# A change to a kernel

A Trainium2 kernel in raw Bass. Each change is traced through the code before it is run; then its result is given, and at the end why.

## The inputs

From the reference program:

~~~python
kernel_name = 'mk_flamingo_gated_d1_seqx_r2_54b98f'
~~~

The reference program's inputs, by name, type and shape:

~~~text
x: float32 [32, 256, 512]
ctx_1024: float32 [32, 256, 512]
g_xattn: float32 [1]
g_ffn: float32 [1]
L0_xattn_Wq: float32 [512, 512]
L0_xattn_bq: float32 [512]
L0_xattn_Wk: float32 [512, 512]
L0_xattn_bk: float32 [512]
L0_xattn_Wv: float32 [512, 512]
L0_xattn_bv: float32 [512]
L0_xattn_Wo: float32 [512, 512]
L0_xattn_bo: float32 [512]
L0_ffn_clip_x: float32 [1]
L0_ffn_clip_down: float32 [1]
L0_ffn_w_gate: float32 [1408, 512]
L0_ffn_w_up: float32 [1408, 512]
L0_ffn_w_down: float32 [512, 1408]
~~~

## The kernel

This version passes the check below. Parts that the changes do not touch are left out, as marked.

~~~python
from contextlib import ExitStack
import concourse.bass as bass
# ... lines 3 to 8 stand in the diff
AX_X = mybir.AxisListType.X
RMAX = bass.bass_isa.ReduceOp.max
P = 128
WS = 16.0
# ... lines 13 to 18 stand in the diff
    B, S, D = x.shape
    I = w_gate.shape[0]
    H = 16
    DK = D // H
    G = 2 * S
    NG = B * S // G
    NT = G // P
    KC = D // P
    HPC = P // DK
    IC = I // P
    KH = S // P
    NU = H * 2 // 2
# ... lines 31 to 37 stand in the diff
    h_dram = nc.dram_tensor("h_spill", [NG, P, IC * G], F32, kind="Internal").ap()
    es = ExitStack()
    with es:
        sem_names = {}
        def sem(name):
            return es.enter_context(nc.semaphore(name))
        def alloc(stack, name, shape, dt):
            return stack.enter_context(nc.sbuf_tensor(name, shape, dt))
        id32 = alloc(es, "id32", [P, P], F32)
        id16 = alloc(es, "id16", [P, P], F16)
        idb = alloc(es, "idb", [P, P], BF16)
        ones32 = alloc(es, "ones32", [P, P], F32)
# ... lines 50 to 52 left out
        small = alloc(es, "small", [P, 64], F32)
        def col(k):
            return small[:, k:k + 1]
        (GX, GF, CX, CD, TGX, TGX256, TGF, M1, M1A, SIGX, SIGD, SX, INVX, M2, M2A, SH, INVH,
         CDN, EX, ED, EX1, ED1, S1, S2) = range(24)
        p1 = ExitStack()
        xbuf = alloc(p1, "xbuf", [P, NT, D], F32)
        cbuf = alloc(p1, "cbuf", [P, NT, D], F32)
        xh = alloc(p1, "xh", [P, NT, D], F16)
        xl = alloc(p1, "xl", [P, NT, D], F16)
        ch = alloc(p1, "ch", [P, NT, D], F16)
        cl = alloc(p1, "cl", [P, NT, D], F16)
# ... lines 65 to 74 stand in the diff
        rs = alloc(p1, "rs", [P, 2, S], F32)
        oh = alloc(p1, "oh", [P, KC, G], F16)
        ol = alloc(p1, "ol", [P, KC, G], F16)
        xres = alloc(p1, "xres", [P, NT, D], F32)
        ndev = alloc(p1, "ndev", [P, NT, D], F32)
        tgbo = alloc(p1, "tgbo", [P, D], F32)
        bvb = alloc(p1, "bvb", [P, D], F32)
        bqk = alloc(p1, "bqk", [P, 2, KC], F32)
        bst = alloc(p1, "bst", [P, NT, 6], F32)
        mv = alloc(p1, "mv", [P, NT, 2], F32)
        rstd = alloc(p1, "rstd", [P, NT], F32)
        bst2 = alloc(p1, "bst2", [P, NT, 6], F32)
        mv2 = alloc(p1, "mv2", [P, NT, 2], F32)
        r2 = alloc(p1, "r2", [P, NT], F32)
# ... lines 89 to 95 stand in the diff
        p1.close()
        p2 = ExitStack()
        wgT = alloc(p2, "wgT", [P, KC, I], BF16)
        wuT = alloc(p2, "wuT", [P, KC, I], BF16)
        wdT = alloc(p2, "wdT", [P, IC, D], BF16)
        wsc = alloc(p2, "wsc", [P, 3, IC], F32)
        winv = alloc(p2, "winv", [P, 3, IC], F32)
        gsc = alloc(p2, "gsc", [P, 2, IC], F32)
        diag = alloc(p2, "diag", [P, KC, P], F32)
# ... lines 105 to 108 left out
        xqT = alloc(p2, "xqT", [P, 2, KC, G], BF16)
        sil = alloc(p2, "sil", [P, 2, G], F32)
        hb = alloc(p2, "hb", [P, 2, IC * G], F32)
        hq = alloc(p2, "hq", [P, 2, IC * G], BF16)
        y = alloc(p2, "y", [P, 2, NT, D], F32)
        p2.close()
        pbs = [es.enter_context(nc.psum_tensor(f"bank{n}", [P, 512], F32)) for n in range(4, 8)]
        spair = [es.enter_context(nc.psum_tensor(f"spair{n}", [P, 2, 512], F32)) for n in range(2)]
        obank = pbs[0]
        pj = pbs[1:4]
        waits_passed = sem("waits_passed")
        ident_zero = sem("ident_zero")
        ident_ready = sem("ident_ready")
        small_in = sem("small_in")
        bias_in = sem("bias_in")
# ... lines 124 to 130 stand in the diff
        w_ready = sem("w_ready")
        x_in = sem("x_in")
        c_in = sem("c_in")
        x_stats = sem("x_stats")
# ... lines 135 to 142 stand in the diff
        x_lo = sem("x_lo")
        c_hi = sem("c_hi")
        c_lo = sem("c_lo")
        turned = sem("turned")
        xT_ready = sem("xT_ready")
        qk_mm = sem("qk_mm")
        qk_hi = sem("qk_hi")
        qk_lo = sem("qk_lo")
        stacked = [sem(f"stacked{c}") for c in range(KC)]
# ... lines 152 to 171 left out
        x1_mv = sem("x1_mv")
        x1_rstd = sem("x1_rstd")
# ... lines 174 to 188 left out
        sig_exp = sem("sig_exp")
# ... lines 190 to 215 left out
        def wait(eng, sem, value, alone=False):
            if isinstance(value, int):
                if value > 0:
                    eng.wait_ge(sem, value)
                return
            eng.wait_ge(sem, value)
# ... lines 222 to 227 stand in the diff
        ffn_half = [0, 1, 0]
        def ffn_view(m):
            nt = IC if m < 2 else KC
            return (hb[:, ffn_half[m], :].rearrange("p (t d) -> p t d", t=nt),
# ... lines 232 to 237 stand in the diff
            sp.dma_start(small[:, CD:CD + 1], clip_down.partition_broadcast(P)).then_inc(small_in, 16)
            sp.dma_start(bqk[:, 0, :], bq.rearrange("(c p) -> p c", p=P), allow_slow_non_contiguous=True).then_inc(bias_in, 16)
# ... lines 240 to 249 stand in the diff
                sp.dma_start(xbuf[:, :, :], xg[n]).then_inc(x_in, 16)
            def load_c(n):
                wait(sp, c_hi, n, alone=True)
                wait(sp, c_lo, n, alone=True)
                sp.dma_start(cbuf[:, :, :], cg[n]).then_inc(c_in, 16)
            def stack(i, j, c):
                wait(sp, qk_hi, i * 8 + 2 * c + 2, alone=True)
# ... lines 257 to 271 stand in the diff
                wait(sp, x1_dev, j * NT, alone=True)
                sp.dma_start(xres[:, :, :], xg[j]).then_inc(res_in, 16)
# ... lines 274 to 290 stand in the diff
                for c in range(KC):
                    stack(i, j, c)
                    if c == 1 and nxt is not None:
                        load_x(nxt)
                        load_c(nxt)
                store_x1(j)
# ... lines 297 to 312 left out
            def store_h(n, par):
                wait(sp, h_done, (n + 1) * IC, alone=True)
# ... lines 315 to 317 left out
            with sp.Fori(0, NG // 2 - 1) as i:
                for par in range(2):
                    wait(sp, f_top, 2 * i + par + 1, alone=True)
# ... lines 321 to 331 left out
            def store_y(n, r, par):
                wait(sp, y_ready, (n + 1) * NT, alone=True)
                sp.dma_start(og[n], y[:, par, :, :]).then_inc(y_out[par], 16)
            with sp.Fori(0, NG // 2 - 1) as i:
                for par in range(2):
                    wait(sp, ht_done, 2 * i + par + 1, alone=True)
# ... lines 338 to 345 left out
        def _(pool):
# ... lines 347 to 351 left out
                pool.affine_select(out=t[:, :], in_=t[:, :], compare_op=ALU.not_equal, fill=1.0, base=0,
                                   pattern=[[-1, P]], channel_multiplier=1).then_inc(ident_ready, 1)
            def low_parts(n):
                wait(pool, x_hi, n + 1)
                wait(pool, turned, n * 8)
                pool.tensor_tensor(xl[:, :, :], xbuf[:, :, :], xh[:, :, :], ALU.subtract).then_inc(x_lo, 1)
# ... lines 358 to 376 stand in the diff
                c, b = g // 2, g % 2
                wait(pool, norm_done, j * NGR + g + 1)
                wait(pool, o_hi, j * NGR + g + 1)
                wait(pool, v_mm, j * NT + NT)
                pool.tensor_tensor(ol[:, c, b * S:b * S + S], o32[:, g % 2, :], oh[:, c, b * S:b * S + S],
                                   ALU.subtract).then_inc(o_lo, 1)
            def residual(j):
                wait(pool, res_in, j * 16 + 16)
                for t in range(NT):
                    pool.tensor_tensor(xres[:, t, :], xres[:, t, :], tgbo[:, :], ALU.add).then_inc(res_bias, 1)
# ... lines 387 to 394 stand in the diff
                residual(j)
                if nxt is not None:
                    x_rstds(nxt)
                for g in range(NGR):
                    o_low(j, g)
                    if g == 2 and nxt is not None:
                        low_parts(nxt)
# ... lines 402 to 408 left out
            pool.partition_all_reduce(small[:, M1A:M1A + 1], small[:, M1:M1 + 1], P, RMAX).then_inc(m1_all, 1)
            pool.wait_ge(m2_part, 1)
            pool.partition_all_reduce(small[:, M2A:M2A + 1], small[:, M2:M2 + 1], P, RMAX).then_inc(m2_all, 1)
            def add_res(n, r, par):
                wait(pool, r_in[par], r * 16 + 16)
                for t in range(NT):
                    wait(pool, y_scaled, n * NT + t + 1)
                    pool.tensor_tensor(y[:, par, t, :], y[:, par, t, :], x2[:, par, t, :], ALU.add).then_inc(y_ready, 1)
            with pool.Fori(0, NG // 2) as i:
                for par in range(2):
# ... lines 419 to 438 stand in the diff
                act.activation(ch[:, :, :], cbuf[:, :, :], ACT.Copy).then_inc(c_hi, 1)
                wait(act, x_norm, n * NT + NT)
                act.activation(xh[:, :, :], xbuf[:, :, :], ACT.Copy).then_inc(x_hi, 1)
            def qk_high(i, g):
# ... lines 443 to 449 stand in the diff
                wait(act, pv_mm, j * NGR + u // 2 - 1 + 2)
                act.activation(pr[:, u % 4, :, :, :].rearrange("p a b q -> p (a b q)"),
                               spair[u % 2][:, :, :].rearrange("p a q -> p (a q)"), ACT.Exp,
                               scale=1.0 / (SC * float(DK) ** 0.5)).then_inc(exp_done, 1)
            def o_high(j, g):
                c, b = g // 2, g % 2
                wait(act, norm_done, j * NGR + g + 1)
                wait(act, v_mm, j * NT + NT)
                act.activation(oh[:, c, b * S:b * S + S], o32[:, g % 2, :], ACT.Copy).then_inc(o_hi, 1)
            def mT_copy(i):
                wait(act, mT_mm, i + 1)
# ... lines 461 to 471 stand in the diff
                if i is not None:
# ... lines 473 to 480 stand in the diff
                    exps(j, 2 * g + 2)
                    exps(j, 2 * g + 3)
                    if i is not None and g + 2 < 8:
                        qk_high(i, g + 2)
                    o_high(j, g)
                    if g == 2 and nxt is not None:
                        high_parts(nxt)
# ... lines 488 to 494 stand in the diff
            body(None, NG - 1, None)
            act.drain().then_inc(phase1, 1)
            for m in range(3):
                src, _, nt = ffn_view(m)
                act.wait_ge(fw_inv, m + 1)
                for t in range(nt):
                    act.activation(src[:, t, :], src[:, t, :], ACT.Identity, scale=winv[:, m, t:t + 1],
                                   bias=small[:, S1:S1 + 1]).then_inc(fw_round, 1)
            def silu(n, par, t):
# ... lines 504 to 506 left out
                act.activation(sil[:, k % 2, :], spair[k % 2][:, 0, :], ACT.Silu,
                               scale=gsc[:, 0, t:t + 1]).then_inc(silu_done, 1)
# ... lines 509 to 515 left out
                    for t in range(IC):
                        silu(2 * i + par, par, t)
            act.wait_ge(sc_step, 6)
            with act.Fori(0, NG // 2) as i:
                for par in range(2):
                    wait(act, h_in[par], i * 16 + 16)
                    act.activation(hb[:, par, :], hb[:, par, :], ACT.Identity, scale=small[:, INVH:INVH + 1],
# ... lines 523 to 556 stand in the diff
                for t in range(NT):
                    dve.bn_stats(bst[:, t, :], xbuf[:, t, :]).then_inc(x_stats, 1)
                wait(dve, x_norm, n * NT, alone=True)
# ... lines 560 to 565 stand in the diff
                for t in range(NT):
                    dve.tensor_scalar(xbuf[:, t, :], xbuf[:, t, :], mv[:, t, 0:1], rstd[:, t:t + 1],
                                      ALU.subtract, ALU.mult).then_inc(x_norm, 1)
            def turn_copy(n, k, dst, bank):
                wait(dve, turned, n * 8 + k + 1)
                dve.tensor_copy(dst[:, k % 4, :, :].rearrange("p a e -> p (a e)"),
                                pj[bank][:, :].bitcast(F16)).then_inc(xT_ready, 1)
# ... lines 573 to 580 stand in the diff
                                         in1=bvb[:, :], op0=ALU.mult, op1=ALU.add).then_inc(v_ready, 1)
            def norm(j, g):
                wait(dve, pv_mm, j * NGR + g + 1 + 2)
                if g >= 2:
                    wait(dve, o_hi, j * NGR + g - 1)
                    wait(dve, o_lo, j * NGR + g - 1)
                dve.reciprocal(rs[:, g % 2, :], obank[:, S:2 * S]).then_inc(recip_done, 1)
                wait(dve, recip_done, j * NGR + g + 1)
                dve.tensor_tensor(o32[:, g % 2, :], obank[:, 0:S], rs[:, g % 2, :], ALU.mult).then_inc(norm_done, 1)
            def key_max(i, u):
                c, b, half = u // 4, (u // 2) % 2, u % 2
                h = HPC * c + 2 * half
# ... lines 593 to 595 left out
            def x1_tile(j, t):
                wait(dve, o_mm, j * NT + t + 1)
                wait(dve, res_bias, j * NT + t + 1)
                dve.scalar_tensor_tensor(out=xres[:, t, :], in0=pj[(t) % 3][:, :],
                                         scalar=small[:, TGX256:TGX256 + 1], in1=xres[:, t, :],
                                         op0=ALU.mult, op1=ALU.add).then_inc(x1_ready, 1)
            def x1_measure(j):
                for t in range(NT):
                    wait(dve, x1_ready, j * NT + t + 1)
                    dve.bn_stats(bst2[:, t, :], xres[:, t, :]).then_inc(x1_stats, 1)
# ... lines 606 to 611 stand in the diff
                for t in range(NT):
                    dve.tensor_scalar(ndev[:, t, :], xres[:, t, :], mv2[:, t, 0:1], r2[:, t:t + 1],
                                      ALU.subtract, ALU.mult).then_inc(x1_dev, 1)
                at = bass.ds(j * NT, NT)
                dve.tensor_copy(mean2[:, at], mv2[:, :, 0])
                dve.tensor_copy(rstd2[:, at], r2[:, :])
                wait(dve, x1_dev, j * NT + NT)
# ... lines 619 to 640 left out
            def body(i, j, nxt):
                if i is not None:
                    qk_low(i, 0)
                    if nxt is not None:
                        x_prep_stats(nxt)
                    qk_low(i, 1)
                for g in range(NGR - 1):
                    if g == 1 and nxt is not None:
                        x_prep_norm(nxt)
                    norm(j, g)
                    if i is not None and g + 2 < 8:
                        qk_low(i, g + 2)
                if i is not None:
# ... lines 654 to 656 left out
                for t in range(NT):
                    if i is not None:
                        v_copy(i, t)
                        key_max(i, 2 + 2 * t)
                        key_max(i, 3 + 2 * t)
                for t in range(NT):
                    x1_tile(j, t)
# ... lines 664 to 672 stand in the diff
            body(NG - 1, NG - 2, None)
            body(None, NG - 1, None)
            dve.wait_ge(x1_max, NG)
            dve.drain().then_inc(phase1, 1)
            dve.tensor_reduce(small[:, M1:M1 + 1], amax2[:, :], AX_X, ALU.max).then_inc(m1_part, 1)
            dve.wait_ge(phase1, 5)
            for m in range(3):
                src, dst, nt = ffn_view(m)
                dve.wait_ge(fw_in, 16 * m + 16)
                dve.tensor_reduce(wsc[:, m, 0:nt], src, AX_X, ALU.max, apply_absolute_value=True).then_inc(fw_max, 1)
                dve.wait_ge(fw_max, m + 1)
                dve.tensor_scalar(wsc[:, m, 0:nt], wsc[:, m, 0:nt], 1.0 / QMAX, None, ALU.mult).then_inc(fw_scale, 1)
                dve.wait_ge(fw_scale, m + 1)
                dve.reciprocal(winv[:, m, 0:nt], wsc[:, m, 0:nt]).then_inc(fw_inv, 1)
                dve.wait_ge(fw_round, [IC, 2 * IC, 2 * IC + KC][m])
                wait(dve, fw_turned, [0, 0, IC][m])
                dve.tensor_scalar(dst, src, MAGIC, QMAX, ALU.subtract, ALU.min).then_inc(fw_top, 1)
                dve.wait_ge(fw_top, m + 1)
                dve.tensor_scalar(dst, dst, -QMAX - 1.0, None, ALU.max).then_inc(fw_int, 1)
                for t in range(IC):
                    u = m * IC + t
                    dve.wait_ge(fw_turned, u + 1)
                    half = pj[u % 3][:, 0:256].bitcast(BF16)
                    if m < 2:
                        dve.tensor_copy((wgT, wuT)[m][:, :, t * P:t * P + P],
                                        half.rearrange("p (k q) -> p k q", k=KC)).then_inc(fw_ready, 1)
                    else:
                        dve.tensor_copy(wdT[:, t, :], half).then_inc(fw_ready, 1)
            dve.wait_ge(const_done, 7)
            dve.wait_ge(m1_all, 1)
            dve.tensor_scalar(small[:, SX:SX + 1], small[:, M1A:M1A + 1], small[:, SIGX:SIGX + 1], 1.0 / QMAX,
                              ALU.mult, ALU.mult).then_inc(sc_step, 1)
            dve.wait_ge(sc_step, 1)
            dve.reciprocal(small[:, INVX:INVX + 1], small[:, SX:SX + 1]).then_inc(sc_step, 1)
            dve.wait_ge(fw_scale, 3)
            dve.tensor_scalar(gsc[:, :, :], wsc[:, 0:2, :], small[:, SX:SX + 1], None, ALU.mult).then_inc(sc_step, 1)
            for c in range(KC):
                dve.tensor_scalar(diag[:, c, :], id32[:, :], wsc[:, 2, c:c + 1], None, ALU.mult).then_inc(diag_ready, 1)
# ... lines 711 to 713 left out
            def f_quant(n, r, par):
                wait(dve, f_in[par], r * 16 + 16)
                for t in range(NT):
                    at = bass.ds(n * NT + t, 1)
                    dve.tensor_scalar(x2[:, par, t, :], x2[:, par, t, :], mean2[:, at], rstd2[:, at],
                                      ALU.subtract, ALU.mult).then_inc(f_norm, 1)
                wait(dve, f_norm, n * NT + NT)
                dve.tensor_scalar(x2[:, par, :, :], x2[:, par, :, :], small[:, INVX:INVX + 1], MAGIC,
                                  ALU.mult, ALU.add).then_inc(f_round, 1)
                wait(dve, f_round, n + 1)
                wait(dve, f_turned, n * 2)
                dve.tensor_scalar(xq[:, :, :], x2[:, par, :, :], MAGIC, QMAX, ALU.subtract, ALU.min).then_inc(f_top, 1)
                wait(dve, f_top, n + 1)
                dve.tensor_scalar(xq[:, :, :], xq[:, :, :], -QMAX - 1.0, None, ALU.max).then_inc(f_int, 1)
            def f_copy(n, par):
                for s in range(2):
                    wait(dve, f_turned, n * 2 + s + 1)
                    dve.tensor_copy(xqT[:, par, 2 * s:2 * s + 2, :].rearrange("p a e -> p (a e)"),
                                    pj[s][:, :].bitcast(BF16)).then_inc(f_ready, 1)
            def h_tile(n, par, t):
# ... lines 734 to 736 left out
                dve.scalar_tensor_tensor(out=hb[:, par, t * G:t * G + G], in0=spair[k % 2][:, 1, :],
                                         scalar=gsc[:, 1, t:t + 1], in1=sil[:, k % 2, :],
                                         op0=ALU.mult, op1=ALU.mult).then_inc(h_done, 1)
# ... lines 740 to 743 left out
            def group(n, par, r, nxt):
                wait(dve, h_out[par], r * 16)
                for t in range(IC):
                    h_tile(n, par, t)
                    if t == 3 and nxt:
                        f_quant(*nxt)
                    if t == 8 and nxt:
                        f_copy(nxt[0], nxt[2])
# ... lines 752 to 762 left out
            dve.tensor_reduce(small[:, M2:M2 + 1], amaxh[:, :], AX_X, ALU.max).then_inc(m2_part, 1)
            dve.wait_ge(m2_all, 1)
            dve.tensor_scalar(small[:, SH:SH + 1], small[:, M2A:M2A + 1], small[:, SIGD:SIGD + 1], 1.0 / QMAX,
                              ALU.mult, ALU.mult).then_inc(sc_step, 1)
            dve.wait_ge(sc_step, 4)
            dve.reciprocal(small[:, INVH:INVH + 1], small[:, SH:SH + 1]).then_inc(sc_step, 1)
            dve.wait_ge(colsc_ready, 1)
            dve.tensor_scalar(csb[:, :], csb[:, :], small[:, SH:SH + 1], small[:, TGF:TGF + 1],
                              ALU.mult, ALU.mult).then_inc(sc_step, 1)
            def h_quant(n, r, par):
                wait(dve, hr_done, n + 1)
                wait(dve, d_mm, (n - 1) * NT)
                dve.tensor_scalar(hq[:, par, :], hb[:, par, :], MAGIC, QMAX, ALU.subtract, ALU.min).then_inc(ht_done, 1)
                wait(dve, ht_done, n + 1)
                dve.tensor_scalar(hq[:, par, :], hq[:, par, :], -QMAX - 1.0, None, ALU.max).then_inc(hq_ready, 1)
            def y_tile(n, r, par, t):
                wait(dve, d_mm, n * NT + t + 1)
                wait(dve, y_out[par], r * 16)
                dve.tensor_tensor(y[:, par, t, :], pbs[t][:, :], csb[:, :], ALU.mult).then_inc(y_scaled, 1)
# ... lines 782 to 795 left out
                    y_tile(2 * i + 1, i, 1, t)
            h_quant(NG - 1, NG // 2 - 1, 1)
            for t in range(NT):
                y_tile(NG - 2, NG // 2 - 1, 0, t)
            for t in range(NT):
                y_tile(NG - 1, NG // 2 - 1, 1, t)
# ... lines 802 to 808 stand in the diff
                pe.wait_ge(w_lo, m + 1)
                for k in range(KC):
# ... lines 811 to 817 stand in the diff
                    last.then_inc(w_turned, 1)
            pe.wait_ge(w_ready, 16)
            def turn(n, k, bank):
                src = (xh, xl) if k < 4 else (ch, cl)
                if k == 0:
                    wait(pe, x_hi, n + 1)
                    wait(pe, x_lo, n + 1)
                if k == 4:
                    wait(pe, c_hi, n + 1)
                    wait(pe, c_lo, n + 1)
                kk = k % 4
                dst = pj[bank][:, :].bitcast(F16)
                for s in range(2):
                    for t in range(NT):
                        last = pe.transpose(dst[:, s * G + t * P:s * G + t * P + P],
                                            src[s][:, t, kk * P:kk * P + P], id16[:, :])
                last.then_inc(turned, 1)
            def three(dst, pairs):
                n = len(pairs)
                for k, (a, b) in enumerate(pairs):
                    pe.matmul(dst, a[0], b[0], start=(k == 0), stop=False)
                    pe.matmul(dst, a[0], b[1], start=False, stop=False)
                    last = pe.matmul(dst, a[1], b[0], start=False, stop=(k == n - 1))
                return last
            def qk(i, g):
                c, w = g // 2, g % 2
                src = (xT, cT)[w]
                if g == 0:
                    wait(pe, xT_ready, i * 8 + 8)
                if g >= 3:
                    wait(pe, qk_lo, i * 8 + g - 2)
                three(pj[g % 3][:, :],
                      [([wT[w][:, k, s, c * P:c * P + P] for s in range(2)], [src[:, k, s, :] for s in range(2)])
                       for k in range(KC)]).then_inc(qk_mm, 1)
            def vproj(i, t):
                if t < 3:
                    wait(pe, qk_lo, i * 8 + 6 + t)
                else:
                    wait(pe, v_ready, i * NT + 1)
                three(pj[(2 + t) % 3][:, :],
                      [([cT[:, k, s, t * P:t * P + P] for s in range(2)], [wT[2][:, k, s, :] for s in range(2)])
                       for k in range(KC)]).then_inc(v_mm, 1)
            def oproj(j, t, i):
# ... lines 861 to 863 left out
                if t < 3 and i is not None:
# ... lines 865 to 869 left out
                three(pj[t % 3][:, :],
                      [([w_[:, k, t * P:t * P + P] for w_ in (oh, ol)], [wT[3][:, k, s, :] for s in range(2)])
                       for k in range(KC)]).then_inc(o_mm, 1)
            def max_unit(i, u):
                c, b, half = u // 4, (u // 2) % 2, u % 2
                if u % 4 == 0:
                    wait(pe, stacked[c], (i + 1) * STK)
# ... lines 877 to 880 left out
                for a in range(2):
                    h = HPC * c + 2 * half + a
                    for qh in range(KH):
                        last = pe.matmul(spair[u % 2][:, a, qh * S:qh * S + S],
                                         qst[0:96, h, b * S + qh * P:b * S + qh * P + P],
                                         kst[0:96, h, b * S:b * S + S], start=True, stop=True)
                last.then_inc(max_mm, 1)
            def turn_max(i):
                wait(pe, max_done, i * NU + NU, alone=True)
                wait(pe, norm_done, i * NGR, alone=True)
                pe.transpose(obank[0:H * 2 * KH, 0:P], mx[:, :, :, :].rearrange("p h b q -> p (h b q)"),
                             id32[:, :]).then_inc(mT_mm, 1)
            def score(j, u):
# ... lines 894 to 900 left out
                for a in range(2):
                    h = HPC * c + 2 * half + a
                    for kh in range(KH):
                        last = pe.matmul(spair[u % 2][:, a, kh * S:kh * S + S],
                                         kst[:, h, b * S + kh * P:b * S + kh * P + P],
                                         qst[:, h, b * S:b * S + S], start=True, stop=True)
                last.then_inc(s_mm, 1)
            def pv(j, g):
                c, b = g // 2, g % 2
                wait(pe, exp_done, j * NU + 2 * g + 2, alone=True)
                if g == 0:
                    wait(pe, v_ready, j * NT + NT, alone=True)
                    wait(pe, mT_ready, j + 1, alone=True)
                else:
                    wait(pe, norm_done, j * NGR + g, alone=True)
                for ones in (False, True):
                    for kh in range(KH):
                        for a in range(HPC):
                            h = HPC * c + a
                            at = S if ones else 0
                            last = pe.matmul(obank[DK * a:DK * a + DK, at:at + S],
                                             onesP[:, :] if ones else v[:, 2 * b + kh, DK * h:DK * h + DK],
# ... lines 923 to 938 left out
            for t in range(NT):
                vproj(0, t)
            for u in range(14):
                max_unit(0, u)
            turns(1, range(2), (v_ready, 2))
            max_unit(0, 14)
# ... lines 945 to 950 stand in the diff
                score(j, 0)
                score(j, 1)
                if i is not None:
                    qk(i, 1)
                for g in range(NGR - 1):
                    score(j, 2 * g + 2)
                    pv(j, g)
                    score(j, 2 * g + 3)
                    if i is not None and g + 2 < 8:
                        qk(i, g + 2)
                if i is not None:
# ... lines 962 to 964 left out
                for t in range(NT):
                    if i is not None:
# ... lines 967 to 969 left out
                for t in range(NT):
                    oproj(j, t, i)
                    if i is not None and t < 3:
                        max_unit(i, 10 + 2 * t)
                        max_unit(i, 11 + 2 * t)
                if nxt is not None:
                    turns(nxt, range(4), (x1_ready, j * NT + 2))
                if i is not None:
                    turn_max(i)
                if nxt is not None:
                    turns(nxt, range(4, 8), None)
# ... lines 981 to 986 left out
            for m in range(3):
                _, src, nt = ffn_view(m)
                pe.wait_ge(fw_int, m + 1)
                for t in range(IC):
                    u = m * IC + t
                    wait(pe, fw_ready, u - 2)
                    dst = pj[u % 3][:, 0:256].bitcast(BF16)
                    for k in range(KC):
                        piece = src[:, t, k * P:k * P + P] if m < 2 else src[:, k, t * P:t * P + P]
                        last = pe.transpose(dst[:, k * P:k * P + P], piece, idb[:, :])
                    last.then_inc(fw_turned, 1)
            pe.wait_ge(diag_ready, KC)
            for c in range(KC):
                last = pe.matmul(obank[:, c * P:c * P + P], ones32[:, :], diag[:, c, :], start=True, stop=True)
            last.then_inc(diag_mm, 1)
            pe.wait_ge(fw_ready, 3 * IC)
            def f_turn(n):
                wait(pe, f_int, n + 1)
                wait(pe, f_ready, n * 2)
                for s in range(2):
                    dst = pj[s][:, :].bitcast(BF16)
                    for k in range(2):
                        for t in range(NT):
                            last = pe.transpose(dst[:, k * G + t * P:k * G + t * P + P],
                                                xq[:, t, (2 * s + k) * P:(2 * s + k) * P + P], idb[:, :])
                    last.then_inc(f_turned, 1)
            def gate_up(n, par, t):
# ... lines 1014 to 1017 left out
                for s, w in enumerate((wgT, wuT)):
                    if s == 1:
                        wait(pe, h_done, n * IC + t - 1)
                    for kc in range(KC):
                        last = pe.matmul(spair[k % 2][:, s, :], w[:, kc, t * P:t * P + P], xqT[:, par, kc, :],
                                         start=(kc == 0), stop=(kc == KC - 1))
                    last.then_inc(gu_mm, 1)
            def group(n, par, nxt):
                for t in range(IC):
                    gate_up(n, par, t)
                    if t == 6 and nxt is not None:
                        f_turn(nxt)
# ... lines 1030 to 1037 left out
            def down(n, par):
                wait(pe, hq_ready, n + 1)
                for t in range(NT):
                    wait(pe, y_scaled, (n - 1) * NT + t + 1)
                    for kc in range(IC):
                        last = pe.matmul(pbs[t][:, :], hq[:, par, kc * G + t * P:kc * G + t * P + P], wdT[:, kc, :],
# ... lines 1044 to 1069 left out
~~~

## The check

Each version is built for the chip and then run in the instruction-level simulator with its race detector on. The run must end, and the outputs must be finite and agree with the reference within bounds. A version can fail by a data race, a semaphore race, a deadlock, NaN or inf, wrong values, a read of memory that it has not written, or a refusal by the build. The simulator fills memory that was never written with NaN and refuses most reads of bytes that still belong to an earlier tile. The race detector takes semaphore waits and drains, with what follows from them, as order. Queue order serves between TensorE's matmuls and transposes, except in the row-tile case below; on another engine it does not order a compute instruction's write after an earlier compute instruction's read, whatever the distance. It also counts as data races, when nothing orders them, two engines on one PSUM bank and 32-partition quadrant, reads included; two matmuls from different row tiles of one tiling mode into one bank and quadrant; and two Pool instructions in which different Q7 cores both read or both write the same 16 partitions, the cores being counted from each operand's start partition. A wait on an engine's compute instruction covers its earlier compute instructions. Most reads of SBUF or PSUM bytes last written under another tensor's name are refused, padding included.

## Change 1, to the kernel above

~~~diff
--- before.py
+++ after.py
@@ -3,6 +3,7 @@
 from concourse import mybir
 F32 = mybir.dt.float32
 F16 = mybir.dt.float16
+I32 = mybir.dt.int32
 BF16 = mybir.dt.bfloat16
 ALU = mybir.AluOpType
 ACT = mybir.ActivationFunctionType
@@ -13,6 +14,8 @@
 QMAX = 127.0
 MAGIC = 1.5 * 2.0 ** 23
 EPS = 1e-5
+NEWTON = 3
+RSQRT_BITS = 1597463007.0
 HIST = ("hi", "lo")
 def gated_block_kernel(nc, x, ctx, g_xattn, g_ffn, Wq, bq, Wk, bk, Wv, bv, Wo, bo,
                        clip_x, clip_down, w_gate, w_up, w_down, out):
@@ -31,7 +34,7 @@
     NGR = NU // 2
     assert G == 512 and KC == 4 and NT == 4 and I % P == 0 and KH == 2
     SC = WS * WS
-    STK = 6 * HPC * 16
+    STK = 3 * HPC * 16
     xg = x.rearrange("b s d -> (b s) d").rearrange("(g t p) d -> g p t d", t=NT, p=P)
     cg = ctx.rearrange("b s d -> (b s) d").rearrange("(g t p) d -> g p t d", t=NT, p=P)
     og = out.rearrange("b s d -> (b s) d").rearrange("(g t p) d -> g p t d", t=NT, p=P)
@@ -65,10 +68,9 @@
         xT = alloc(p1, "xT", [P, KC, 2, G], F16)
         cT = alloc(p1, "cT", [P, KC, 2, G], F16)
         wT = [alloc(p1, f"w{n}T", [P, KC, 2, D], F16) for n in "qkvo"]
-        qkh = alloc(p1, "qkh", [P, KC, 2, G], F16)
-        qkl = alloc(p1, "qkl", [P, KC, 2, G], F16)
-        qst = alloc(p1, "qst", [P, H, G], F16)
-        kst = alloc(p1, "kst", [P, H, G], F16)
+        parts = alloc(p1, "parts", [P, KC, 4, G], F16)
+        stacks = alloc(p1, "stacks", [P, 2, H, G], F16)
+        qst, kst = stacks[:, 0, :, :], stacks[:, 1, :, :]
         v = alloc(p1, "v", [P, NT, D], F32)
         pr = alloc(p1, "pr", [P, 4, 2, KH, S], F32)
         o32 = alloc(p1, "o32", [P, 2, S], F32)
@@ -89,7 +91,7 @@
         am2 = alloc(p1, "am2", [P, NT], F32)
         ve = alloc(p1, "ve", [P, 2, NT], F32)
         rt = alloc(p1, "rt", [P, 2, NT], F32)
-        nw = alloc(p1, "nw", [P, 2, 4, NT], F32)
+        nw = alloc(p1, "nw", [P, 2, 3, NT], F32)
         mx = alloc(p1, "mx", [P, H, 2, KH], F32)
         mT = alloc(p1, "mT", [H * 2 * KH, P], F16)
         onesP = alloc(p1, "onesP", [P, DK], F32)
@@ -124,7 +126,8 @@
         tanh_done = sem("tanh_done")
         const_done = sem("const_done")
         stack_ready = sem("stack_ready")
-        w_in = sem("w_in")
+        w_in = [sem(f"w_in{n}") for n in range(2)]
+        ones_ready = sem("ones_ready")
         w_hi = sem("w_hi")
         w_lo = sem("w_lo")
         w_turned = sem("w_turned")
@@ -135,8 +138,7 @@
         x_mv = sem("x_mv")
         x_rstd = sem("x_rstd")
         var_eps = [sem("x_var_eps"), sem("x1_var_eps")]
-        root_ln = [sem("x_root_ln"), sem("x1_root_ln")]
-        root_exp = [sem("x_root_exp"), sem("x1_root_exp")]
+        guessed = [sem("x_rstd_guessed"), sem("x1_rstd_guessed")]
         newton = [sem("x_newton"), sem("x1_newton")]
         x_norm = sem("x_norm")
         x_hi = sem("x_hi")
@@ -222,6 +224,7 @@
             if alone:
                 eng.sem_inc(waits_passed, 1)
         block = es.enter_context(nc.Block())
+        w_buf, w_hb, w_lb = (cbuf, xbuf), (ch, xh), (cl, xl)
         w_nat = [w.rearrange("(t p) d -> p t d", p=P) for w in (Wq, Wk, Wv, Wo)]
         ffn_nat = [w_gate.rearrange("(t p) d -> p t d", p=P), w_up.rearrange("(t p) d -> p t d", p=P),
                    w_down.rearrange("(t p) d -> p t d", p=P)]
@@ -232,6 +235,8 @@
                     hq[:, ffn_half[m], :].rearrange("p (t d) -> p t d", t=nt), nt)
         @block.sync
         def _(sp):
+            for m in range(2):
+                sp.dma_start(w_buf[m][:, :, :], w_nat[m]).then_inc(w_in[m], 16)
             sp.dma_start(small[:, GX:GX + 1], g_xattn.partition_broadcast(P)).then_inc(small_in, 16)
             sp.dma_start(small[:, GF:GF + 1], g_ffn.partition_broadcast(P)).then_inc(small_in, 16)
             sp.dma_start(small[:, CX:CX + 1], clip_x.partition_broadcast(P)).then_inc(small_in, 16)
@@ -240,10 +245,10 @@
             sp.dma_start(bqk[:, 1, :], bk.rearrange("(c p) -> p c", p=P), allow_slow_non_contiguous=True).then_inc(bias_in, 16)
             sp.dma_start(bvb[:, :], bv.partition_broadcast(P)).then_inc(bias_in, 16)
             sp.dma_start(tgbo[:, :], bo.partition_broadcast(P)).then_inc(bias_in, 16)
-            for m in range(4):
-                wait(sp, w_hi, m)
-                wait(sp, w_lo, m)
-                sp.dma_start(cbuf[:, :, :], w_nat[m]).then_inc(w_in, 16)
+            for m in range(2, 4):
+                wait(sp, w_hi, m - 1)
+                wait(sp, w_lo, m - 1)
+                sp.dma_start(w_buf[m % 2][:, :, :], w_nat[m]).then_inc(w_in[m % 2], 16)
             def load_x(n):
                 wait(sp, x_hi, n, alone=True)
                 wait(sp, x_lo, n, alone=True)
@@ -257,15 +262,14 @@
                 wait(sp, qk_lo, i * 8 + 2 * c + 2, alone=True)
                 if j is not None:
                     wait(sp, s_mm, j * NU + 4 * c + 4, alone=True)
-                for j4 in range(HPC):
-                    h = HPC * c + j4
-                    rows = slice(DK * j4, DK * j4 + DK)
-                    for src, w, dst, quad in ((qkh, 0, qst, 0), (qkh, 0, qst, 1), (qkl, 0, qst, 2),
-                                              (qkh, 1, kst, 0), (qkl, 1, kst, 1), (qkh, 1, kst, 2)):
-                        sp.dma_start(dst[DK * quad:DK * quad + DK, h, :], src[rows, c, w, :]).then_inc(stacked[c], 16)
+                for a in range(HPC):
+                    rows = slice(DK * a, DK * a + DK)
+                    for quad, pick in ((0, slice(0, 4, 2)), (1, slice(0, 4, 3)), (2, slice(1, 3))):
+                        sp.dma_start(stacks[DK * quad:DK * quad + DK, :, HPC * c + a, :],
+                                     parts[rows, c, pick, :]).then_inc(stacked[c], 16)
             def mrow(i):
                 wait(sp, mT_ready, i + 1, alone=True)
-                sp.dma_start(qst[96:97, :, :].rearrange("o h (r q) -> o (h r) q", q=P),
+                sp.dma_start(stacks[96:97, 0, :, :].rearrange("o h (r q) -> o (h r) q", q=P),
                              mT[:, :]).then_inc(mrow_in, 16)
             def load_res(j):
                 wait(sp, x1_stored, j * 16, alone=True)
@@ -274,17 +278,19 @@
             def store_x1(j):
                 wait(sp, x1_ready, j * NT + NT, alone=True)
                 sp.dma_start(og[j], xres[:, :, :]).then_inc(x1_stored, 16)
+            wait(sp, w_hi, 3)
+            wait(sp, w_lo, 3)
+            load_c(0)
             wait(sp, w_hi, 4)
             wait(sp, w_lo, 4)
             load_x(0)
-            load_c(0)
             load_x(1)
             load_c(1)
-            wait(sp, stack_ready, 4)
             for c in range(KC):
                 stack(0, None, c)
             load_x(2)
             load_c(2)
+            wait(sp, stack_ready, 2)
             mrow(0)
             load_res(0)
             def body(i, j, nxt):
@@ -358,19 +364,23 @@
                 wait(pool, c_hi, n + 1)
                 pool.tensor_tensor(cl[:, :, :], cbuf[:, :, :], ch[:, :, :], ALU.subtract).then_inc(c_lo, 1)
             def root(n, which):
-                src, dst, moments, done = ((mv, rstd, x_mv, x_rstd), (mv2, r2, x1_mv, x1_rstd))[which]
-                wait(pool, moments, n * NT + NT, alone=True)
-                pool.tensor_scalar(ve[:, which, :], src[:, :, 1], EPS, None, ALU.add).then_inc(var_eps[which], 1)
-                wait(pool, root_exp[which], n + 1)
-                a = [nw[:, which, k, :] for k in range(4)]
+                dst, done = ((rstd, x_rstd), (r2, x1_rstd))[which]
+                a = [nw[:, which, k, :] for k in range(3)]
                 r0 = rt[:, which, :]
-                pool.tensor_tensor(a[0], r0, r0, ALU.mult).then_inc(newton[which], 1)
-                wait(pool, newton[which], n * 3 + 1)
-                pool.tensor_tensor(a[1], a[0], ve[:, which, :], ALU.mult).then_inc(newton[which], 1)
-                wait(pool, newton[which], n * 3 + 2, alone=True)
-                pool.tensor_scalar(a[2], a[1], -0.5, 1.5, ALU.mult, ALU.add).then_inc(newton[which], 1)
-                wait(pool, newton[which], n * 3 + 3)
-                pool.tensor_tensor(dst[:, :], r0, a[2], ALU.mult).then_inc(done, 1)
+                wait(pool, guessed[which], n + 1)
+                k = n * (4 * NEWTON - 1)
+                for step in range(NEWTON):
+                    pool.tensor_tensor(a[0], r0, r0, ALU.mult).then_inc(newton[which], 1)
+                    wait(pool, newton[which], k + 4 * step + 1)
+                    pool.tensor_tensor(a[1], a[0], ve[:, which, :], ALU.mult).then_inc(newton[which], 1)
+                    wait(pool, newton[which], k + 4 * step + 2, alone=True)
+                    pool.tensor_scalar(a[2], a[1], -0.5, 1.5, ALU.mult, ALU.add).then_inc(newton[which], 1)
+                    wait(pool, newton[which], k + 4 * step + 3)
+                    if step < NEWTON - 1:
+                        pool.tensor_tensor(r0, r0, a[2], ALU.mult).then_inc(newton[which], 1)
+                        wait(pool, newton[which], k + 4 * step + 4)
+                    else:
+                        pool.tensor_tensor(dst[:, :], r0, a[2], ALU.mult).then_inc(done, 1)
             def x_rstds(n):
                 root(n, 0)
             def o_low(j, g):
@@ -387,8 +397,12 @@
             def x1_rstds(j):
                 root(j, 1)
             pool.wait_ge(const_done, 5)
+            pool.wait_ge(w_turned, 16)
             x_rstds(0)
             low_parts(0)
+            pool.memset(stacks[96:128, :, :, :].rearrange("p w h t -> p (w h t)").bitcast(F32), 0.0).then_inc(stack_ready, 1)
+            pool.wait_ge(stack_ready, 1)
+            pool.memset(stacks[96:97, 1, :, :], SC).then_inc(stack_ready, 1)
             x_rstds(1)
             low_parts(1)
             def body(j, nxt):
@@ -419,20 +433,18 @@
                     add_res(2 * i + par, i, par)
         @block.scalar
         def _(act):
-            act.wait_ge(small_in, 64)
-            act.activation(small[:, TGX:TGX + 1], small[:, GX:GX + 1], ACT.Tanh).then_inc(tanh_done, 1)
-            act.activation(small[:, TGF:TGF + 1], small[:, GF:GF + 1], ACT.Tanh).then_inc(tanh_done, 1)
-            act.activation(small[:, EX:EX + 1], small[:, CX:CX + 1], ACT.Exp, scale=-1.0).then_inc(sig_exp, 1)
-            act.activation(small[:, ED:ED + 1], small[:, CD:CD + 1], ACT.Exp, scale=-1.0).then_inc(sig_exp, 1)
+            def constants():
+                act.wait_ge(small_in, 64)
+                act.activation(small[:, TGX:TGX + 1], small[:, GX:GX + 1], ACT.Tanh).then_inc(tanh_done, 1)
+                act.activation(small[:, TGF:TGF + 1], small[:, GF:GF + 1], ACT.Tanh).then_inc(tanh_done, 1)
+                act.activation(small[:, EX:EX + 1], small[:, CX:CX + 1], ACT.Exp, scale=-1.0).then_inc(sig_exp, 1)
+                act.activation(small[:, ED:ED + 1], small[:, CD:CD + 1], ACT.Exp, scale=-1.0).then_inc(sig_exp, 1)
             for m in range(4):
-                act.wait_ge(w_in, 16 * m + 16)
-                wait(act, w_turned, 4 * m)
-                act.activation(ch[:, :, :], cbuf[:, :, :], ACT.Copy, scale=WS).then_inc(w_hi, 1)
-            def root(n, which):
-                wait(act, var_eps[which], n + 1)
-                act.activation(rt[:, which, :], ve[:, which, :], ACT.Ln).then_inc(root_ln[which], 1)
-                wait(act, root_ln[which], n + 1)
-                act.activation(rt[:, which, :], rt[:, which, :], ACT.Exp, scale=-0.5).then_inc(root_exp[which], 1)
+                act.wait_ge(w_in[m % 2], 16 * (m // 2) + 16)
+                wait(act, w_turned, 4 * m - 4)
+                act.activation(w_hb[m % 2][:, :, :], w_buf[m % 2][:, :, :], ACT.Copy, scale=WS).then_inc(w_hi, 1)
+                if m == 1:
+                    constants()
             def high_parts(n):
                 wait(act, c_in, n * 16 + 16)
                 wait(act, turned, n * 8)
@@ -443,7 +455,7 @@
                 c, w = g // 2, g % 2
                 wait(act, qk_mm, i * 8 + g + 1)
                 wait(act, stacked[c], i * STK)
-                act.activation(qkh[:, c, w, :], pj[g % 3][:, :], ACT.Identity,
+                act.activation(parts[:, c, 2 * w, :], pj[g % 3][:, :], ACT.Identity,
                                bias=bqk[:, w, c:c + 1]).then_inc(qk_hi, 1)
             def exps(j, u):
                 wait(act, s_mm, j * NU + u + 1)
@@ -461,11 +473,10 @@
                 wait(act, mrow_in, i * 16)
                 act.activation(mT[:, :], obank[0:H * 2 * KH, 0:P], ACT.Copy, scale=-1.0 / SC).then_inc(mT_ready, 1)
             act.wait_ge(const_done, 5)
-            root(0, 0)
+            act.wait_ge(w_turned, 16)
             high_parts(0)
             for g in range(8):
                 qk_high(0, g)
-            root(1, 0)
             high_parts(1)
             mT_copy(0)
             def body(i, j, nxt):
@@ -473,8 +484,6 @@
                     qk_high(i, 0)
                 exps(j, 0)
                 exps(j, 1)
-                if nxt is not None:
-                    root(nxt, 0)
                 if i is not None:
                     qk_high(i, 1)
                 for g in range(NGR - 1):
@@ -488,7 +497,6 @@
                 o_high(j, NGR - 1)
                 if i is not None:
                     mT_copy(i)
-                root(j, 1)
             with act.Fori(1, NG - 1) as i:
                 body(i, i - 1, i + 1)
             body(NG - 1, NG - 2, None)
@@ -523,34 +531,41 @@
                                    bias=small[:, S1:S1 + 1]).then_inc(hr_done, 1)
         @block.vector
         def _(dve):
-            dve.memset(qst[96:128, :, :], 0.0).then_inc(stack_ready, 1)
-            dve.memset(kst[96:128, :, :], 0.0).then_inc(stack_ready, 1)
-            dve.wait_ge(stack_ready, 2)
-            dve.memset(kst[96:97, :, :], SC).then_inc(stack_ready, 1)
-            dve.memset(onesP[:, :], 1.0 / WS).then_inc(stack_ready, 1)
-            dve.memset(ones32[:, :], 1.0).then_inc(stack_ready, 1)
-            dve.memset(small[:, S1:S1 + 1], MAGIC).then_inc(stack_ready, 1)
-            dve.wait_ge(tanh_done, 2)
-            dve.wait_ge(bias_in, 64)
-            dve.tensor_scalar(small[:, TGX256:TGX256 + 1], small[:, TGX:TGX + 1], 1.0 / SC, None,
-                              ALU.mult).then_inc(const_done, 1)
-            dve.tensor_scalar(tgbo[:, :], tgbo[:, :], small[:, TGX:TGX + 1], None, ALU.mult).then_inc(const_done, 1)
-            dve.tensor_scalar(bqk[:, :, :], bqk[:, :, :], WS, None, ALU.mult).then_inc(const_done, 1)
-            dve.wait_ge(sig_exp, 2)
-            dve.tensor_scalar(small[:, EX1:EX1 + 1], small[:, EX:EX + 1], 1.0, None, ALU.add).then_inc(const_done, 1)
-            dve.tensor_scalar(small[:, ED1:ED1 + 1], small[:, ED:ED + 1], 1.0, None, ALU.add).then_inc(const_done, 1)
-            dve.wait_ge(const_done, 5)
-            dve.reciprocal(small[:, SIGX:SIGX + 1], small[:, EX1:EX1 + 1]).then_inc(const_done, 1)
-            dve.reciprocal(small[:, SIGD:SIGD + 1], small[:, ED1:ED1 + 1]).then_inc(const_done, 1)
+            dve.memset(onesP[:, :], 1.0 / WS).then_inc(ones_ready, 1)
+            dve.memset(ones32[:, :], 1.0).then_inc(ones_ready, 1)
+            dve.memset(small[:, S1:S1 + 1], MAGIC).then_inc(ones_ready, 1)
+            def constants():
+                dve.wait_ge(tanh_done, 2)
+                dve.wait_ge(bias_in, 64)
+                dve.tensor_scalar(small[:, TGX256:TGX256 + 1], small[:, TGX:TGX + 1], 1.0 / SC, None,
+                                  ALU.mult).then_inc(const_done, 1)
+                dve.tensor_scalar(tgbo[:, :], tgbo[:, :], small[:, TGX:TGX + 1], None, ALU.mult).then_inc(const_done, 1)
+                dve.tensor_scalar(bqk[:, :, :], bqk[:, :, :], WS, None, ALU.mult).then_inc(const_done, 1)
+                dve.wait_ge(sig_exp, 2)
+                for a, b in ((EX, EX1), (ED, ED1)):
+                    dve.tensor_scalar(small[:, b:b + 1], small[:, a:a + 1], 1.0, None, ALU.add).then_inc(const_done, 1)
+                dve.wait_ge(const_done, 5)
+                for a, b in ((EX1, SIGX), (ED1, SIGD)):
+                    dve.reciprocal(small[:, b:b + 1], small[:, a:a + 1]).then_inc(const_done, 1)
             for m in range(4):
+                if m == 2:
+                    constants()
                 dve.wait_ge(w_hi, m + 1)
-                dve.scalar_tensor_tensor(out=cl[:, :, :], in0=cbuf[:, :, :], scalar=WS, in1=ch[:, :, :],
-                                         op0=ALU.mult, op1=ALU.subtract).then_inc(w_lo, 1)
+                wait(dve, w_turned, 4 * m - 4)
+                dve.scalar_tensor_tensor(out=w_lb[m % 2][:, :, :], in0=w_buf[m % 2][:, :, :], scalar=WS,
+                                         in1=w_hb[m % 2][:, :, :], op0=ALU.mult, op1=ALU.subtract).then_inc(w_lo, 1)
                 for k in range(KC):
                     u = 4 * m + k
                     dve.wait_ge(w_turned, u + 1)
                     dve.tensor_copy(wT[m][:, k, :, :].rearrange("p a e -> p (a e)"),
                                     pj[u % 3][:, :].bitcast(F16)).then_inc(w_ready, 1)
+            def guess(n, which):
+                src, moments = ((mv, x_mv), (mv2, x1_mv))[which]
+                wait(dve, moments, n * NT + NT)
+                dve.tensor_scalar(ve[:, which, :], src[:, :, 1], EPS, None, ALU.add).then_inc(var_eps[which], 1)
+                wait(dve, var_eps[which], n + 1)
+                dve.tensor_scalar(rt[:, which, :].bitcast(I32), ve[:, which, :].bitcast(I32), -0.5, RSQRT_BITS,
+                                  ALU.mult, ALU.add).then_inc(guessed[which], 1)
             def x_prep_stats(n):
                 wait(dve, x_in, n * 16 + 16)
                 wait(dve, x_rstd, n)
@@ -560,6 +575,7 @@
                 for t in range(NT):
                     wait(dve, x_stats, n * NT + t + 1, alone=True)
                     dve.bn_aggr(mv[:, t, :], bst[:, t, :]).then_inc(x_mv, 1)
+                guess(n, 0)
             def x_prep_norm(n):
                 wait(dve, x_rstd, n + 1)
                 wait(dve, x_mv, n * NT + NT)
@@ -573,8 +589,8 @@
             def qk_low(i, g):
                 c, w = g // 2, g % 2
                 wait(dve, qk_hi, i * 8 + g + 1)
-                dve.scalar_tensor_tensor(out=qkl[:, c, w, :], in0=pj[g % 3][:, :], scalar=bqk[:, w, c:c + 1],
-                                         in1=qkh[:, c, w, :], op0=ALU.add, op1=ALU.subtract).then_inc(qk_lo, 1)
+                dve.scalar_tensor_tensor(out=parts[:, c, 2 * w + 1, :], in0=pj[g % 3][:, :], scalar=bqk[:, w, c:c + 1],
+                                         in1=parts[:, c, 2 * w, :], op0=ALU.add, op1=ALU.subtract).then_inc(qk_lo, 1)
             def v_copy(i, t):
                 wait(dve, v_mm, i * NT + t + 1)
                 dve.scalar_tensor_tensor(out=v[:, t, :], in0=pj[(2 + t) % 3][:, :], scalar=1.0 / WS,
@@ -606,6 +622,7 @@
                 for t in range(NT):
                     wait(dve, x1_stats, j * NT + t + 1, alone=True)
                     dve.bn_aggr(mv2[:, t, :], bst2[:, t, :]).then_inc(x1_mv, 1)
+                guess(j, 1)
             def x1_spread(j):
                 wait(dve, x1_rstd, j + 1)
                 wait(dve, x1_mv, j * NT + NT)
@@ -664,9 +681,9 @@
                     if i is not None and t < 3:
                         key_max(i, 10 + 2 * t)
                         key_max(i, 11 + 2 * t)
-                x1_measure(j)
                 if nxt is not None:
                     prep_turns(nxt, 1)
+                x1_measure(j)
                 x1_spread(j)
             with dve.Fori(1, NG - 1) as i:
                 body(i, i - 1, i + 1)
@@ -802,7 +819,7 @@
         @block.tensor
         def _(pe):
             pe.wait_ge(ident_ready, 3)
-            pe.wait_ge(stack_ready, 6)
+            pe.wait_ge(ones_ready, 3)
             pe.sem_inc(pv_mm, 2)
             for m in range(4):
                 pe.wait_ge(w_hi, m + 1)
@@ -811,7 +828,7 @@
                     u = 4 * m + k
                     wait(pe, w_ready, u - 2)
                     dst = pj[u % 3][:, :].bitcast(F16)
-                    for s, src in enumerate((ch, cl)):
+                    for s, src in enumerate((w_hb[m % 2], w_lb[m % 2])):
                         for t in range(NT):
                             last = pe.transpose(dst[:, s * D + t * P:s * D + t * P + P],
                                                 src[:, t, k * P:k * P + P], id16[:, :])
@@ -945,6 +962,7 @@
             max_unit(0, 15)
             turns(1, range(2, 8), (v_ready, 2))
             turn_max(0)
+            pe.wait_ge(stack_ready, 2)
             def body(i, j, nxt):
                 if i is not None:
                     qk(i, 0)
~~~

### Trace

1. Hunks in order.
- Adds `I32`, `NEWTON = 3`, `RSQRT_BITS`.
- `STK` falls from 6·HPC·16 to 3·HPC·16.
- `qkh`, `qkl` merge into `parts` [P,KC,4,G]; `qst`, `kst` become views of `stacks` [P,2,H,G]; `nw` shrinks.
- `w_in` becomes two semaphores; `ones_ready` and `guessed` are new; `root_ln`, `root_exp` go.
- Weights alternate between `cbuf/ch/cl` and `xbuf/xh/xl`; SP loads weights 0 and 1 first.
- `stack` issues 3 DMAs per head; `mrow` writes through `stacks`.
- The SP prologue is reordered and waits `stack_ready` 2.
- Pool `root` runs three Newton steps; Pool takes over the `stacks` memsets and waits `w_turned` 16.
- ACT defers its constants, loses `root`, writes `parts`.
- DVE defers its constants, gains `guess`, writes `parts`; `x1_measure` moves after `prep_turns`.
- PE waits `ones_ready` 3, and `stack_ready` 2 after `turn_max(0)`.

2. Shapes. KC=4 gives D=512, DK=32, HPC=4, S=256, NU=16, NGR=8. `stack` issues 4·3 = 12 DMAs per c, 192 increments, and `STK` = 192. The `parts` slots are 0 q-hi, 1 q-lo, 2 k-hi, 3 k-lo. The picks are (0,2), (0,3), (1,2), so q is hi, hi, lo and k is hi, lo, hi, as in the old table. Both sides are [32,2,512]. SBUF is unchanged: 16 KiB for `parts`, 32 KiB for `stacks`.

3. Weight double buffer. Does a load or split overwrite live data?
- The load for m=2 waits `w_hi` 1 and `w_lo` 1, both readers of `cbuf` for m=0. The load for m=3 waits 2 and 2.
- ACT waits `w_in[0]` 16, `w_in[1]` 16, `w_in[0]` 32, `w_in[1]` 32; each semaphore has one DMA in flight.
- ACT at m=2 waits `w_turned` 4, covering PE's reads of `ch` for m=0. PE waited `w_lo` 1 before those, so DVE's read of `ch` is covered too. m=3 waits 8.
- DVE has the same `w_turned` wait for `cl`, `xl`.
- `load_c(0)` follows `w_hi` 3, `w_lo` 3; `load_x(0)` follows 4 and 4.
- `high_parts(0)` and `low_parts(0)` follow `w_turned` 16.
Each overwrite has its reader waited for.

4. Deferred constants, a cycle? ACT `constants()` after m=1 needs only `small_in` 64. DVE `constants()` before m=2 needs `tanh_done`, `bias_in`, `sig_exp`; SP issues those DMAs before its first wait. `const_done` still totals 7. No cycle forms.

5. Newton counting. Each call makes 4+4+3 = 11 increments and k = 11n. For n=0 the waits are 1,2,3,4, then 5,6,7,8, then 9,10,11; for n=1 they run 12 to 22. The write of `a[0]` in step 1 follows wait 4, which covers its reader (increment 2). The write of `r0` follows wait 3 and reads itself in place. `a[0]` of the next call follows earlier waits on the same semaphore. `a[2]` is read by the final `dst` instruction, signalled on `done`; the next call's write is ordered through `guessed`, if DVE waited `done` first (step 6). All operands start at partition 0 and span 128 partitions, so each core keeps its own 16.

6. `guess` writes `ve` and `rt`, which Pool read in the previous call. For which=0, `x_prep_stats(n)` has `wait(dve, x_rstd, n)` before `guess(n, 0)`. For which=1, `x1_spread(j-1)` waited `x1_rstd` j earlier on the DVE queue. Pool's read of `ve` is ordered by `guessed`, which follows the `var_eps` wait. The next `bn_aggr` over `mv` follows `x_rstd` n, hence `guess`. The write of `rstd` by Pool against the `x_prep_norm(n-1)` reads: `wait(dve, x_norm, n * NT, alone=True)` precedes `guess(n)`. For `r2`, `wait(dve, x1_dev, …)` covers the `tensor_scalar` reads. The later `tensor_copy(rstd2[:, at], r2)` has no increment; a wait on any later DVE compute instruction, such as the `bn_stats` that raises `x1_stats`, covers it before `guess(j+1, 1)`. These close.

7. The guess value. The Trainium skill, "VectorE: DVE Perf Modes", states that integer operands are converted to fp32 and are exact only below 2^24. For bits near 2^30 the error is at most about 64 units of 2^23 per binade, negligible for a seed of 3.4% error. For variance 1.0 the bits are 1065353216, and 1597463007 − 532676608 = 1064786399, about 0.966, inside int32. Three steps take the error to about 1.7e-3, 4.6e-6, then fp32 rounding. The output dtype I32 converts the value back. A build check on int32 operands with float immediates is not settled by the printed lines.

8. The Pool memsets. `stacks[96:128]` as F32 has 8192 elements per partition on 32 partitions; the second covers partition 96 alone. The check counts cores from each operand's start partition: both start at 96, so core 0 writes partitions 96–111 in both. The rule concerns different cores on the same 16 partitions, and here it is the same core; `pool.wait_ge(stack_ready, 1)` also separates them. Against the other Pool instructions on 128 partitions, core 6 serves partitions 96–111, while the memset uses core 0. Is that counted? Neighbours: before the first memset stands the `cl` subtract of `low_parts(0)`, which writes partitions 96–111 by core 6, with no wait in between. After the second memset stands `root(1, 0)`, whose wait on `guessed` does not follow from `stack_ready` 2 by any printed line: SP waits on it only before `mrow(0)`, PE only after `turn_max(0)`. The wording "different Q7 cores both read or both write the same 16 partitions" names partitions and not bytes. Taken as written, the `cl` write (core 6, partitions 96–111) and the memset (core 0, partitions 96–111) are both writes, unordered. In the passing version these memsets ran on DVE, and every printed Pool operand starts at partition 0. The Trainium skill, "GPSIMD Engine Reference", warns that consecutive Pool instructions are no barrier between cores. Nothing between `then_inc(c_lo, 1)` and the memset waits on `c_lo` or drains. The pair is unordered on every schedule.

9. Other users of `stacks[96:128]`. `mrow(0)` follows `wait(sp, stack_ready, 2)`. `max_unit` reads `[0:96]` only; `score` follows `pe.wait_ge(stack_ready, 2)`. The `stack` DMAs write partitions 0–95, disjoint from the memsets, so the removed wait is not needed. All accesses use the name `stacks`. The waits at 1 and 2 are met by single ordered increments.

10. `ones_ready` 3 covers `onesP`, `ones32`, `S1` for PE; ACT's later use of `S1` follows through PE semaphores. The three increments come from one engine.

11. Removed ACT `root`, a deadlock? DVE `guess(nxt, 0)` sits in `x_prep_stats`, Pool answers in `x_rstds(nxt)` after `residual(j)`, and `x_prep_norm` waits at g=1, the old positions. `x_rstds(1)` needs `load_x(1)`, which follows `x_hi` 1 and `x_lo` 1, both before the memsets. `x1_measure` after `prep_turns`: PE `turns` needs `x1_ready`, given by `x1_tile`, and `x_lo`, `c_lo` from Pool at g=2, ahead of `x1_rstds`. The bodies of `prep_turns`, `turns` and the DVE prologue are left out. The printed lines show no cycle.

12. Weighing. Counts, buffer reuse and values close in steps 2–7 and 9–11. The one open place is step 8: new Pool writes starting at partition 96, beside the `cl` write and the following Newton writes, with no wait. If the rule applies only to overlapping bytes, the version passes, the line `pool.wait_ge(stack_ready, 1)` closing the riskiest pair. The rule as worded covers two writes or two reads by partition, which points to a conflict independent of bytes, and it is met in the prologue on every schedule. A build refusal of the int32 form ranks below. The forecast is a data race between the `cl` subtract and the first Pool memset.

Verdict before the run: it fails with a data race (chance of passing: 36 in 100).

### Result

The version failed with a data race.

~~~text
RaceCondition: Serialization hazard (Pool instruction with Q7 core 6 writing SBUF partitions 96-111 then Pool instruction with Q7 core 0 writing SBUF partitions 96-111): the earlier instruction is Pool instruction #25 and engine Pool is only synchronized with Pool instructions through #23 when the current instruction issues; two Q7 cores both reading, or both writing, the same 16 SBUF partitions at the same time can corrupt data and hang the Pool engine (seen on trn2 hardware). Make the Pool engine wait for the earlier instruction's completion before it issues the current one.
Earlier instruction:
I-607 :  PL TensorTensor wait:S[c_hi]>=1 out=[dt.float16@cl_set:[[2048, 128], [1, 2048]]] in=[dt.float32@cbuf_set:[[2048, 128], [1, 2048]], dt.float16@ch_set:[[2048, 128], [1, 2048]]] op=AluOpType.subtract  update:S[c_lo]++1
Current instruction:
I-608 :  PL Memset out=[dt.float32@stacks_set+786432:[[8192, 32], [1, 8192]]] mode=Const constant=0  update:S[stack_ready]++1
~~~

## Trying a fix

Step 8 found it: #25 is the `cl` subtract (I-607, core 6), and I-608 is the first `stacks` memset (core 0). Pool is synchronized only through #23. A repair that keeps these memsets in their place on Pool must order both ends, so `root(1, 0)` also waits for the second memset.

~~~diff
--- before.py
+++ after.py
@@ -401,7 +401,9 @@
             x_rstds(0)
             low_parts(0)
+            pool.wait_ge(c_lo, 1)
             pool.memset(stacks[96:128, :, :, :].rearrange("p w h t -> p (w h t)").bitcast(F32), 0.0).then_inc(stack_ready, 1)
             pool.wait_ge(stack_ready, 1)
             pool.memset(stacks[96:97, 1, :, :], SC).then_inc(stack_ready, 1)
+            pool.wait_ge(stack_ready, 2)
             x_rstds(1)
             low_parts(1)
~~~

The wait for `c_lo` 1 covers #25 and all earlier Pool instructions. The wait for `stack_ready` 2 holds the `nw` writes of `root(1, 0)` behind the second memset. Both counts come from earlier Pool instructions, so no cycle or changed count arises, and no space is added. The remaining risk is a fault the first one hid: the int32 guess, its accuracy, or an ordering in left-out prologue lines. Chance of passing: 87 in 100.

The patched version passed the check.

The run confirms that the two waits clear the report and that no further fault shows in the simulator; the patched version was not run on a chip. The patch cures the fault and keeps the memsets on Pool. It gives up the overlap of the `cl` subtract with the first memset, and of the second memset with `root(1, 0)`. No run tested the `stack_ready` 2 wait alone, so its need is not proven by a run.

## Why change 1 failed

The deciding rule comes from the check and the message: two unordered Pool instructions conflict when different Q7 cores both write the same 16 partitions, whatever the tensors, with cores counted from each operand's start partition. Before the change the memsets ran on DVE, and every printed Pool operand starts at partition 0, so each core kept its own partitions.

The message says that such a pair can corrupt data and hang the Pool engine, as seen on trn2.

The trace in hindsight. Step 8 decided it, naming the exact pair and the cores. Step 2's "SBUF is unchanged" is false by 32 bytes a partition: `nw` falls from 128 to 96. Step 8's "core 0 writes partitions 96–111 in both" is false of the second memset, which writes partition 96 alone, as that step's first sentence says. Step 12's doubt is settled: the rule goes by partitions, not bytes. The second unordered pair, the `SC` memset against `root(1, 0)`, is closed in the patched version; whether it fails alone is not run. Step 11 rested on left-out lines and step 7 left the int32 build check open; the build accepted that form, and the patched version clears both in the simulator only.

To carry over. When an instruction is added or moved to Pool, count the cores of each operand from that operand's start partition, and do the same for the Pool instructions before and after it. Where a different core serves the same 16 partitions in two of them, and both write there or both read there, even in different tensors, check that Pool has waited for the earlier one's completion, directly or through a chain of waits or a drain, before it issues the later one.
